# A change to a kernel

A Trainium2 kernel in raw Bass. Each change is traced through the code before it is run; then its result is given, and at the end why.

## The inputs

The reference program's inputs, by name, type and shape:

~~~text
x: float32 [50000, 64]
src: int32 [50000]
dst: int32 [50000]
edge_weight: float32 [50000]
edge_weight_n2: float32 [50000]
L0_gnn_W: float32 [64, 64]
L0_gnn_b: float32 [64]
L0_gnn_deg_coeff: float32 [2]
L0_gnn_coeff_param: float32 [3]
L0_gnn_scale_param: float32 [1]
L1_gnn_mW1: float32 [128, 128]
L1_gnn_mb1: float32 [128]
L1_gnn_mW2: float32 [128, 64]
L1_gnn_mb2: float32 [64]
L1_gnn_uW1: float32 [128, 128]
L1_gnn_ub1: float32 [128]
L1_gnn_uW2: float32 [128, 64]
L1_gnn_ub2: float32 [64]
~~~

## The kernel

This version passes the check below. Parts that the changes do not touch are left out, as marked.

~~~python
import concourse.bass as bass
from concourse import mybir
from contextlib import ExitStack
FP32 = mybir.dt.float32
INT32 = mybir.dt.int32
ALU = mybir.AluOpType
ACT = mybir.ActivationFunctionType
AX = mybir.AxisListType
P = 128
N = 50000
E = 50000
D = 64
DH = 128
R = 8
BLOCK = P * R
BLOCKS = -(-N // BLOCK)
LAST_BASE = N - BLOCK
SLOTS = 6
ROUNDS = BLOCKS // SLOTS
# ... lines 20 to 26 stand in the diff
LAST_T = TILES - FULL * P
REST = E - FULL * P * P
REST_T, REST_E = REST // P, REST % P
EPS_LN = 1e-5
EPS_SIM = 1e-8
assert BLOCKS % SLOTS == 1 and SLOTS % 2 == 0 and GROUPS % 2 == 0 and TILES * P >= E and REST_E > 0
class Steps:
    def __init__(self, eng, sem, start=0):
        self.eng, self.sem, self.n, self.made = eng, sem, start, 0
    def mark(self, ins):
        self.n = self.n + 1
        self.made += 1
        ins.then_inc(self.sem, 1)
    def wait(self):
        self.eng.wait_ge(self.sem, self.n)
    def link(self, ins):
        self.mark(ins)
# ... lines 44 to 57 stand in the diff
          mW1, mb1, mW2, mb2, uW1, ub1, uW2, ub2, out):
    ctx = ExitStack()
    with ctx:
        def sb(name, shape, dt=FP32):
            return ctx.enter_context(nc.sbuf_tensor(name, shape, dt))
        def table(name, shape):
            return nc.dram_tensor(name, shape, FP32, kind="Internal").ap()
        tabs = {name: table(name, [ROWS, D]) for name in ("wh", "x1")}
        tabs["h1_agg"] = table("h1_agg", [2 * ROWS, D])
        tabs["ends"] = table("ends", [2, TILES, P])
# ... lines 68 to 74 stand in the diff
            w_blk=sb("w_blk", [P, 2 * D]),
            b_rows=sb("b_rows", [1, R, D]),
            ones_row=sb("ones_row", [1, P]),
            mw1=sb("mw1", [P, DH]), mb1_col=sb("mb1_col", [P, 1]),
            mw2=sb("mw2", [P, D]), mb2_row=sb("mb2_row", [P, D]),
# ... lines 80 to 87 stand in the diff
                scale_param, mW1, mb1, mW2, mb2, uW1, ub1, uW2, ub2)
        node_phase0(nc, c, tabs, x)
        edge_phase(nc, c, tabs, layer=0)
        node_phase1(nc, c, tabs)
        edge_phase(nc, c, tabs, layer=1)
        node_phase2(nc, c, tabs, out)
def prepare(nc, c, tabs, src, dst, edge_weight, edge_weight_n2, W, b, deg_coeff, coeff_param,
            scale_param, mW1, mb1, mW2, mb2, uW1, ub1, uW2, ub2):
    with ExitStack() as ctx:
        def sb(name, shape, dt=FP32):
            return ctx.enter_context(nc.sbuf_tensor(name, shape, dt))
        def sem(name):
            return c["held"].enter_context(nc.semaphore(name))
# ... lines 101 to 106 stand in the diff
        soft = [sb(f"soft{i}", [P, TC + 1]) for i in range(3)]
        differ = sb("differ", [P, TC])
        dc = sb("dc", [P, 2])
        cp = sb("cp", [P, 3])
        cps = [sb(f"cps{i}", [P, 3]) for i in range(4)]
        pads_made, rows_loaded, consts_loaded = sem("pads_made"), sem("rows_loaded"), sem("consts_loaded")
        pool_steps, pool_made, dve_steps = sem("pool_steps"), sem("pool_made"), sem("dve_steps")
# ... lines 114 to 119 stand in the diff
            @block.sync
            def _(sp):
                sp.wait_ge(pads_made, 4)
                n = 0
# ... lines 124 to 133 left out
                sp.wait_ge(rows_ready, 1)
# ... lines 135 to 141 left out
            def _(act):
# ... lines 143 to 154 left out
                with nc.allow_non_contiguous_dma(reason="bias columns"):
                    for to, of in loads:
                        act.dma_start(to, of).then_inc(consts_loaded, 16)
# ... lines 158 to 162 left out
                nc.scalar.activation(soft[2][:], soft[1][:], ACT.Ln, bias=1.0).then_inc(soft_log, 1)
            @block.gpsimd
            def _(pool):
                steps = Steps(pool, pool_steps)
                for i in range(2):
                    nc.gpsimd.iota(rows_i[0:LAST_T, i, FULL, :], pattern=[[1, P]], base=N,
                                   channel_multiplier=0).then_inc(pads_made, 1)
                for i in range(2):
# ... lines 171 to 193 stand in the diff
                        q = P if ch < FULL else LAST_T
# ... lines 195 to 200 stand in the diff
                dve.wait_ge(rows_loaded, 12 * 16)
                for i in range(2):
                    steps.mark(nc.vector.tensor_copy(rows_f[:, i, 0:FULL, :], rows_i[:, i, 0:FULL, :]))
# ... lines 204 to 209 stand in the diff
                for i in range(2):
                    steps.mark(nc.vector.tensor_copy(flat(ef[:, i, 0:GROUPS, :]), c["bank"][i][:, 0:TC]))
                    steps.mark(nc.vector.tensor_copy(flat(c["edge_i"][0][:, i, 0:GROUPS, :]), c["bank"][i][:, 0:TC]))
                    steps.mark(nc.vector.tensor_scalar(flat(c["edge_i"][1][:, i, 0:GROUPS, :]), c["bank"][i][:, 0:TC],
                                                       2.0, None, ALU.mult))
                steps.mark(nc.vector.tensor_copy(adj[:], c["bank"][2][:, 0:TC]))
                dve.wait_ge(consts_loaded, 14 * 16)
                steps.mark(nc.vector.tensor_scalar(soft[0][:, 0:TC], c["bank"][3][:, 0:TC], dc[:, 0:1], dc[:, 1:2],
                                                   ALU.mult, ALU.add))
                steps.link(nc.vector.tensor_copy(soft[0][:, TC:TC + 1], deg[:, TC:TC + 1]))
                nc.vector.scalar_tensor_tensor(soft[2][:], soft[0][:], -1.0, soft[0][:], ALU.mult, ALU.max).then_inc(soft_in, 1)
                steps.link(nc.vector.tensor_reduce(cps[3][:, 0:1], cp[:], AX.X, ALU.max))
                nc.vector.tensor_scalar(cps[0][:], cp[:], cps[3][:, 0:1], None, ALU.subtract).then_inc(mix_in, 1)
# ... lines 223 to 227 left out
                steps.link(nc.vector.reciprocal(cps[3][:, 2:3], cps[3][:, 1:2]))
                steps.link(nc.vector.tensor_scalar(cps[2][:], cps[1][:], cps[3][:, 2:3], None, ALU.mult))
                dve.wait_ge(soft_log, 1)
                steps.link(nc.vector.scalar_tensor_tensor(soft[1][:], soft[0][:], 0.0, soft[2][:],
# ... lines 232 to 250 stand in the diff
    return (k * SLOTS + s) * BLOCK
def rows(a):
    return a.rearrange("p (r d) -> p r d", d=D)
def by_row(a):
    return a.unsqueeze(2).to_broadcast([P, R, D])
class Slots:
    def __init__(self, nc, c, ctx, tag):
        self.nc, self.ctx, self.tag, self.held = nc, ctx, tag, c["held"]
    def bufs(self, name, shape, n=SLOTS, dt=FP32):
        return [self.ctx.enter_context(self.nc.sbuf_tensor(f"{self.tag}_{name}{s}", shape, dt)) for s in range(n)]
    def sem(self, name):
        return self.held.enter_context(self.nc.semaphore(f"{self.tag}_{name}"))
    def sems(self, name, n=SLOTS):
        return [self.held.enter_context(self.nc.semaphore(f"{self.tag}_{name}{s}")) for s in range(n)]
class LayerNorm:
    def __init__(self, nc, c, slots, h):
        self.nc, self.c, self.h = nc, c, h
        self.x, self.xc, self.sq = (slots.bufs(n, [P, R * D]) for n in ("x", "xc", "sq"))
        self.total, self.mean, self.ssq, self.std, self.rstd = (
            slots.bufs(n, [P, R]) for n in ("total", "mean", "ssq", "std", "rstd"))
        self.x_in = slots.sems("x_in")
        (self.total_ready, self.mean_ready, self.xc_ready, self.sq_ready, self.ssq_ready,
         self.std_ready, self.rstd_ready, self.h_ready) = (
            slots.sem(n) for n in ("total_ready", "mean_ready", "xc_ready", "sq_ready", "ssq_ready",
                                    "std_ready", "rstd_ready", "h_ready"))
# ... lines 276 to 301 left out
    def dve_h(self, dve, s, k):
        dve.wait_ge(self.std_ready, count(s, k))
        self.nc.vector.reciprocal(self.rstd[s][:], self.std[s][:]).then_inc(self.rstd_ready, 1)
        dve.wait_ge(self.rstd_ready, count(s, k))
        self.nc.vector.scalar_tensor_tensor(self.h[s], rows(self.xc[s][:]), 0.0, by_row(self.rstd[s][:]),
                                            ALU.max, ALU.mult).then_inc(self.h_ready, 1)
def node_phase0(nc, c, tabs, x):
    with ExitStack() as ctx:
        slots = Slots(nc, c, ctx, "n0")
        h, hT, wh, x1 = (slots.bufs(n, [P, R * D]) for n in ("h", "hT", "wh", "x1"))
        ln = LayerNorm(nc, c, slots, [rows(a[:]) for a in h])
        stored = slots.sems("stored")
        turned, hT_ready, wh_done, wh_ready, x1_ready = (
            slots.sem(n) for n in ("turned", "hT_ready", "wh_done", "wh_ready", "x1_ready"))
        pads_stored = c["held"].enter_context(nc.semaphore("n0_pads_stored"))
        turn_bank, wh_bank = c["bank"][0:2], c["bank"][2:4]
        block = ctx.enter_context(nc.Block())
        @block.sync
        def _(sp):
            for name in ("wh", "x1"):
                sp.dma_start(tabs[name][N:ROWS, :], c["zeros"][:, 0:D]).then_inc(pads_stored, 16)
            sp.dma_start(rows_of(tabs["h1_agg"], 2 * N, 2), c["zeros"][:, 0:2 * D]).then_inc(pads_stored, 16)
            def store(s, k):
                sp.wait_ge(x1_ready, count(s, k))
                sp.wait_ge(wh_ready, count(s, k))
                base = base_of(s, k)
                if base is LAST_BASE:
                    sp.wait_ge(stored[SLOTS - 1], 32 * k)
                sp.dma_start(rows_of(tabs["wh"], base), wh[s][:]).then_inc(stored[s], 16)
                sp.dma_start(rows_of(tabs["x1"], base), x1[s][:]).then_inc(stored[s], 16)
            def load(s, k):
                if began(k):
                    sp.wait_ge(x1_ready, count(s, k, SLOTS))
                sp.dma_start(ln.x[s][:], rows_of(x, base_of(s, k))).then_inc(ln.x_in[s], 16)
            rounds_of_blocks(sp, [(-SLOTS, store), (0, load)])
            sp.wait_ge(pads_stored, 48)
            for s in range(SLOTS):
                sp.wait_ge(stored[s], 32 * (ROUNDS + (s == 0)))
# ... lines 340 to 353 left out
                nc.vector.scalar_tensor_tensor(x1[s][:], wh[s][:], c["mix"][:, 2:3], ln.x[s][:],
                                               ALU.mult, ALU.add).then_inc(x1_ready, 1)
# ... lines 356 to 387 left out
                nc.tensor.matmul(wh_bank[s % 2][:], c["ones_row"][:], c["b_rows"][:].rearrange("p r d -> p (r d)"), start=True, stop=False)
# ... lines 389 to 393 left out
def node_phase1(nc, c, tabs):
    with ExitStack() as ctx:
        slots = Slots(nc, c, ctx, "n1")
# ... lines 397 to 399 left out
        halves_zero = c["held"].enter_context(nc.semaphore("n1_halves_zero"))
        block = ctx.enter_context(nc.Block())
        @block.sync
        def _(sp):
# ... lines 404 to 411 left out
            def load(s, k):
                if began(k):
                    sp.wait_ge(ln.xc_ready, count(s, k, SLOTS))
                sp.dma_start(ln.x[s][:], rows_of(tabs["x1"], base_of(s, k))).then_inc(ln.x_in[s], 16)
            rounds_of_blocks(sp, [(1 - SLOTS, store), (0, load)])
            for s in range(SLOTS):
                sp.wait_ge(stored[s], 16 * (ROUNDS + (s == 0)))
# ... lines 419 to 427 left out
        def _(pool):
            for s in range(SLOTS):
                nc.gpsimd.memset(h_agg[s][:, :, 1, :], 0.0).then_inc(halves_zero, 1)
            rounds_of_blocks(pool, [(0, lambda s, k: ln.pool_centre(pool, s, k))])
        @block.scalar
# ... lines 433 to 644 stand in the diff
        H = BLOCK // 2
        x1, res = slots.bufs("x1", [P, R, D]), slots.bufs("res", [P, R, D])
        hs = slots.bufs("hs", [P, R, 2, D])
        hsT, hid = slots.bufs("hsT", [P, BLOCK], 2), slots.bufs("hid", [P, BLOCK], 2)
        x1_in, hs_in, stored = (slots.sems(n) for n in ("x1_in", "hs_in", "stored"))
        x1_biased, turned, low_ready, high_ready, hid_done, hid_ready, mlp_done, res_ready = (
            slots.sem(n) for n in ("x1_biased", "turned", "low_ready", "high_ready", "hid_done", "hid_ready",
                                   "mlp_done", "res_ready"))
        bank = c["bank"]
# ... lines 654 to 656 left out
        def _(sp):
            def store(s, k):
                sp.wait_ge(res_ready, count(s, k))
# ... lines 660 to 663 left out
            def load(s, k):
                if began(k):
                    sp.wait_ge(turned, count(s, k, SLOTS))
                    sp.wait_ge(res_ready, count(s, k, SLOTS))
                sp.dma_start(hs[s][:].rearrange("p r w d -> p (r w d)"),
                             rows_of(tabs["h1_agg"], 2 * base_of(s, k), 2 * R)).then_inc(hs_in[s], 16)
                sp.dma_start(x1[s][:].rearrange("p r d -> p (r d)"),
                             rows_of(tabs["x1"], base_of(s, k))).then_inc(x1_in[s], 16)
# ... lines 672 to 681 left out
        def earlier(eng, sem, s, k, per=1):
# ... lines 683 to 756 left out
~~~

## The check

Each version is built for the chip and then run in the instruction-level simulator with its race detector on. The run must end, and the outputs must be finite and agree with the reference within bounds. A version can fail by a data race, a semaphore race, a deadlock, NaN or inf, wrong values, a read of memory that it has not written, or a refusal by the build. The simulator fills memory that was never written with NaN and refuses most reads of bytes that still belong to an earlier tile.

## Change 1, to the kernel above

~~~diff
--- before.py
+++ after.py
@@ -20,7 +20,8 @@
 G = 4
 TILES = 392
 GROUPS = TILES // G
-GPAIRS = GROUPS // 2
+WK = 3
+WINDOW = P * WK
 ROWS = N + P
 CHUNKS = -(-TILES // P)
 FULL = CHUNKS - 1
@@ -44,14 +45,10 @@
         self.wait()
 def began(k):
     return not isinstance(k, int) or k > 0
-def rounds(eng, n, first=0):
-    yield first
-    with eng.Fori(first + 1, n) as k:
-        yield k
-def count(s, k, back=0):
-    return SLOTS * k + s + 1 - back
-def has(s, k, back):
-    return not isinstance(k, int) or count(s, k, back) > 0
+def count(s, k, back=0, slots=0):
+    return (slots or SLOTS) * k + s + 1 - back
+def has(s, k, back, slots=0):
+    return not isinstance(k, int) or count(s, k, back, slots) > 0
 def rows_of(tab, base, r=R):
     return tab[bass.ds(base, P * r), :].rearrange("(p r) d -> p (r d)", r=r)
 def build(nc, x, src, dst, edge_weight, edge_weight_n2, W, b, deg_coeff, coeff_param, scale_param,
@@ -68,7 +65,11 @@
         c = dict(
             held=ctx,
             ident=sb("ident", [P, P]),
-            upper=sb("upper", [P, P]),
+            not_before=sb("not_before", [P, G * P]),
+            near=sb("near", [1, 1], INT32),
+            first_i=sb("first_i", [1, TILES], INT32),
+            first_f=sb("first_f", [P, GROUPS, G]),
+            in_window=sb("in_window", [P, WK]),
             zeros=sb("zeros", [P, R * D]),
             eps_ln=sb("eps_ln", [P, 1]),
             trash=sb("trash", [P, G]),
@@ -80,8 +81,8 @@
             uw1=sb("uw1", [P, DH]), ub1_col=sb("ub1_col", [P, 1]),
             uw2=sb("uw2", [P, D]), ub2_row=sb("ub2_row", [P, D]),
             mix=sb("mix", [P, 3]),
-            edge_f=sb("edge_f", [P, 3, GROUPS + 2, G]),
-            edge_i=[sb(f"edge_i{layer}", [P, 2, GROUPS + 2, G], INT32) for layer in range(2)],
+            edge_f=sb("edge_f", [P, 3, GROUPS, G]),
+            edge_i=[sb(f"edge_i{layer}", [P, 2, GROUPS, G], INT32) for layer in range(2)],
             bank=[ctx.enter_context(nc.psum_tensor(f"bank{i}", [P, 512], FP32)) for i in range(8)],
         )
         prepare(nc, c, tabs, src, dst, edge_weight, edge_weight_n2, W, b, deg_coeff, coeff_param,
@@ -101,6 +102,12 @@
         rows_i = sb("rows_i", [P, 2, CHUNKS, P], INT32)
         rows_f = sb("rows_f", [P, 4, CHUNKS, P])
         trash_i = sb("trash_i", [P, G], INT32)
+        in_window_i = sb("in_window_i", [P, WK], INT32)
+        least, greatest, first, short = (sb(n, [P, CHUNKS]) for n in ("least", "greatest", "first", "short"))
+        below_n = sb("below_n", [P, CHUNKS, P])
+        ones_col = sb("ones_col", [P, 1])
+        first_row = sb("first_row", [1, TILES])
+        shorts = sb("shorts", [1, 1])
         TC = GROUPS * G
         adj = sb("adj", [P, TC])
         deg = sb("deg", [P, TC + 1])
@@ -114,6 +121,8 @@
         rows_ready, cols_done, soft_in, soft_exp, mix_in, mix_exp = (
             sem("rows_ready"), sem("cols_done"), sem("soft_in"), sem("soft_exp"), sem("mix_in"),
             sem("mix_exp"))
+        stats_clear, first_ready, first_done, first_row_ready, first_spread = (
+            sem("stats_clear"), sem("first_ready"), sem("first_done"), sem("first_row_ready"), sem("first_spread"))
         soft_log, cols_taken, ends_stored, blk_clear = (
             sem("soft_log"), sem("cols_taken"), sem("ends_stored"), sem("blk_clear"))
         with nc.Block() as block:
@@ -171,23 +180,25 @@
                     nc.gpsimd.memset(rows_f[0:LAST_T, 2 + i, FULL, :], 0.0).then_inc(pads_made, 1)
                 nc.gpsimd.memset(c["w_blk"][:], 0.0).then_inc(blk_clear, 1)
                 steps.mark(nc.gpsimd.memset(c["ident"][:], 0.0))
-                steps.mark(nc.gpsimd.memset(c["upper"][:], 1.0))
+                steps.mark(nc.gpsimd.memset(c["not_before"][:], 1.0))
+                for a, value in ((least, 0.0), (greatest, 0.0), (ones_col, 1.0)):
+                    nc.gpsimd.memset(a[:], value).then_inc(stats_clear, 1)
+                steps.mark(nc.gpsimd.iota(in_window_i[:], pattern=[[1, WK]], base=0, channel_multiplier=WK))
                 steps.link(nc.gpsimd.iota(trash_i[:], pattern=[[0, G]], base=N, channel_multiplier=1))
+                nc.gpsimd.memset(c["ones_row"][:], 1.0).then_inc(pool_made, 1)
                 nc.gpsimd.affine_select(out=c["ident"][:], in_=c["ident"][:], compare_op=ALU.not_equal,
                                         fill=1.0, base=0, pattern=[[-1, P]],
                                         channel_multiplier=1).then_inc(pool_made, 1)
-                nc.gpsimd.affine_select(out=c["upper"][:], in_=c["upper"][:], compare_op=ALU.is_ge,
-                                        fill=0.0, base=0, pattern=[[1, P]],
+                nc.gpsimd.affine_select(out=c["not_before"][:], in_=c["not_before"][:], compare_op=ALU.is_ge,
+                                        fill=0.0, base=0, pattern=[[1, G * P]],
                                         channel_multiplier=-1).then_inc(pool_made, 1)
                 nc.gpsimd.tensor_copy(c["trash"][:], trash_i[:]).then_inc(pool_made, 1)
+                nc.gpsimd.tensor_copy(c["in_window"][:], in_window_i[:]).then_inc(pool_made, 1)
                 nc.gpsimd.memset(c["zeros"][:], 0.0).then_inc(pool_made, 1)
-                nc.gpsimd.memset(c["ones_row"][:], 1.0).then_inc(pool_made, 1)
                 nc.gpsimd.memset(c["eps_ln"][:], EPS_LN).then_inc(pool_made, 1)
-                for layer in range(2):
-                    nc.gpsimd.memset(c["edge_i"][layer][:, :, GROUPS:GROUPS + 2, :], 0).then_inc(pool_made, 1)
             @block.tensor
             def _(pe):
-                pe.wait_ge(pool_made, 1)
+                pe.wait_ge(pool_made, 7)
                 pe.wait_ge(rows_ready, 1)
                 for i in range(4):
                     for ch in range(CHUNKS):
@@ -195,6 +206,17 @@
                         last = nc.tensor.transpose(c["bank"][i][:, ch * P:ch * P + q],
                                                    rows_f[0:q, i, ch, :], c["ident"][0:q, 0:q])
                     last.then_inc(cols_done, 1)
+                pe.wait_ge(first_ready, 1)
+                pe.wait_ge(stats_clear, 3)
+                for ch in range(CHUNKS):
+                    q = P if ch < FULL else LAST_T
+                    nc.tensor.transpose(c["bank"][4][0:1, ch * P:ch * P + q], first[0:q, ch:ch + 1],
+                                        c["ident"][0:q, 0:q])
+                nc.tensor.matmul(c["bank"][5][0:1, 0:CHUNKS], ones_col[:], short[:], start=True,
+                                 stop=True).then_inc(first_done, 1)
+                pe.wait_ge(first_row_ready, 1)
+                nc.tensor.matmul(c["bank"][6][:, 0:TC], c["ones_row"][:], first_row[:], start=True,
+                                 stop=True).then_inc(first_spread, 1)
             @block.vector
             def _(dve):
                 steps = Steps(dve, dve_steps)
@@ -204,6 +226,24 @@
                 steps.mark(nc.vector.tensor_copy(rows_f[0:LAST_T, 0, FULL, :], rows_i[0:LAST_T, 0, FULL, :]))
                 nc.vector.tensor_copy(rows_f[0:LAST_T, 1, FULL, :],
                                       rows_i[0:LAST_T, 1, FULL, :]).then_inc(rows_ready, 1)
+                steps.wait()
+                dve.wait_ge(rows_ready, 1)
+                dve.wait_ge(stats_clear, 3)
+                for q, ch in ((P, slice(0, FULL)), (LAST_T, slice(FULL, CHUNKS))):
+                    steps.mark(nc.vector.tensor_reduce(least[0:q, ch], rows_f[0:q, 1, ch, :], AX.X, ALU.min))
+                    steps.link(nc.vector.scalar_tensor_tensor(below_n[0:q, ch, :], rows_f[0:q, 1, ch, :], float(N),
+                                                              rows_f[0:q, 1, ch, :], ALU.is_lt, ALU.mult))
+                    steps.link(nc.vector.tensor_reduce(greatest[0:q, ch], below_n[0:q, ch, :], AX.X, ALU.max))
+                steps.link(nc.vector.tensor_scalar(first[:], least[:], float(ROWS - WINDOW), None, ALU.min))
+                steps.link(nc.vector.tensor_tensor(greatest[:], greatest[:], first[:], ALU.subtract))
+                nc.vector.tensor_scalar(short[:], greatest[:], WINDOW - 0.5, None, ALU.is_gt).then_inc(first_ready, 1)
+                dve.wait_ge(first_done, 1)
+                nc.vector.tensor_copy(first_row[:], c["bank"][4][0:1, 0:TC]).then_inc(first_row_ready, 1)
+                steps.mark(nc.vector.tensor_copy(c["first_i"][:], c["bank"][4][0:1, 0:TC]))
+                steps.link(nc.vector.tensor_reduce(shorts[:], c["bank"][5][0:1, 0:CHUNKS], AX.X, ALU.add))
+                steps.mark(nc.vector.tensor_scalar(c["near"][:], shorts[:], 0.5, None, ALU.is_lt))
+                dve.wait_ge(first_spread, 1)
+                steps.mark(nc.vector.tensor_copy(c["first_f"][:].rearrange("p g j -> p (g j)"), c["bank"][6][:, 0:TC]))
                 dve.wait_ge(cols_done, 4)
                 ef = c["edge_f"]
                 flat = lambda a: a.rearrange("p g j -> p (g j)")
@@ -232,19 +272,21 @@
                                                           ALU.max, ALU.add))
                 steps.mark(nc.vector.tensor_tensor(flat(ef[:, 2, 0:GROUPS, :]), adj[:], soft[1][:, 0:TC], ALU.mult))
                 steps.link(nc.vector.tensor_scalar(c["mix"][:], cps[2][:], soft[1][:, TC:TC + 1], None, ALU.mult))
-def rounds_of_blocks(eng, parts):
+def rounds_of_blocks(eng, parts, slots=0, blocks=0):
+    slots, blocks = slots or SLOTS, blocks or BLOCKS
+    full = blocks // slots
     def steps(k):
-        for j in range(SLOTS):
+        for j in range(slots):
             for offset, part in parts:
-                s, r = (j + offset) % SLOTS, k + (j + offset) // SLOTS
-                if not isinstance(k, int) or 0 <= r * SLOTS + s < BLOCKS:
+                s, r = (j + offset) % slots, k + (j + offset) // slots
+                if not isinstance(k, int) or 0 <= r * slots + s < blocks:
                     part(s, r)
     steps(0)
     steps(1)
-    with eng.Fori(2, ROUNDS) as k:
+    with eng.Fori(2, full) as k:
         steps(k)
-    steps(ROUNDS)
-    steps(ROUNDS + 1)
+    steps(full)
+    steps(full + 1)
 def base_of(s, k):
     if isinstance(k, int) and k * SLOTS + s == BLOCKS - 1:
         return LAST_BASE
@@ -433,212 +475,279 @@
         def _(act):
             rounds_of_blocks(act, [(-2, lambda s, k: ln.act_std(act, s, k)), (0, lambda s, k: ln.act_square(act, s, k))])
 def edge_phase(nc, c, tabs, layer):
-    gathered = tabs["wh"] if layer == 0 else tabs["h1_agg"]
-    added_to = tabs["x1"] if layer == 0 else tabs["h1_agg"]
-    OWNER = layer
-    L = f"e{layer}"
     with ExitStack() as ctx:
-        def two(name, shape, dt=FP32):
-            return [ctx.enter_context(nc.sbuf_tensor(f"{L}_{name}{s}", shape, dt)) for s in range(2)]
-        def pair(name):
-            return [c["held"].enter_context(nc.semaphore(f"{L}_{name}{s}")) for s in range(2)]
-        owners = two("owners", [P, G * P])
-        ids = two("ids", [P, 2, G], INT32)
-        ef = two("ef", [P, 3, G])
-        ends = two("ends", [P, G, 2, D])
-        same = two("same", [P, G, P])
-        later = two("later", [P, G])
-        to_trash = two("to_trash", [P, 3, G])
-        to = two("to", [P, G], INT32)
-        msgs = two("msgs", [P, G, D])
-        sums = two("sums", [P, G, D])
-        if layer == 0:
-            prod, sq = two("prod", [P, G, D]), two("sq", [P, G, 2, D])
-            dot, norm2, norm = two("dot", [P, G]), two("norm2", [P, G, 2]), two("norm", [P, G, 2])
-            small = two("small", [P, 7, G])
-        else:
-            endsT, hid = two("endsT", [P, G * P]), two("hid", [P, G * P])
-        owners_in, same_ready, ids_ready, gathers_in, to_ready, msgs_ready = (
-            pair(n) for n in ("owners_in", "same_ready", "ids_ready", "gathers_in", "to_ready", "msgs_ready"))
-        summed, sums_ready, added = (pair(n) for n in ("summed", "sums_ready", "added"))
-        if layer == 0:
-            sq_ready, norm2_ready, norm_ready = (pair(n) for n in ("sq_ready", "norm2_ready", "norm_ready"))
-        else:
-            turned, endsT_ready, hid_done, hid_ready, mlp_done = (
-                pair(n) for n in ("turned", "endsT_ready", "hid_done", "hid_ready", "mlp_done"))
-        steps_sem = c["held"].enter_context(nc.semaphore(f"{L}_steps"))
-        waited = c["held"].enter_context(nc.semaphore(f"{L}_waited"))
-        bank = c["bank"]
+        slots = Slots(nc, c, ctx, f"e{layer}")
+        t = EdgeBuffers(slots, layer)
         block = ctx.enter_context(nc.Block())
+        def both_ways(eng, program):
+            near = eng.value_load(c["near"][0:1, 0:1], min_val=0, max_val=1)
+            with eng.If(near > 0):
+                program(True)
+            with eng.Else():
+                program(False)
         @block.sync
         def _(sp):
-            for k in rounds(sp, GPAIRS):
-                for s in range(2):
-                    if began(k):
-                        sp.wait_ge(same_ready[s], k)
-                    numbers = tabs["ends"][OWNER, bass.ds((2 * k + s) * G, G), :].rearrange("t e -> (t e)")
-                    sp.dma_start(owners[s][:], numbers.partition_broadcast(P)).then_inc(owners_in[s], 16)
+            both_ways(sp, lambda near: edge_loads(nc, sp, c, tabs, t, layer, near))
         @block.gpsimd
         def _(pool):
-            def gathers(s, j):
-                for w in range(2):
-                    at = w if layer == 0 else 1 - w
-                    pool.indirect_dma_start(
-                        out=ends[s][:, j, at, :], out_offset=None, in_=gathered,
-                        in_offset=bass.IndirectOffsetOnAxis(ap=ids[s][:, w, j:j + 1], axis=0),
-                    ).then_inc(gathers_in[s], 16)
-            def scatter(s, k, j):
-                if j:
-                    pool.wait_ge(added[s], 16 * G * k + 16 * j)
-                elif s:
-                    pool.wait_ge(added[0], 16 * G * (k + 1))
-                elif began(k):
-                    pool.wait_ge(added[1], 16 * G * k)
-                pool.sem_inc(waited, 1)
-                pool.indirect_dma_start(
-                    out=added_to, out_offset=bass.IndirectOffsetOnAxis(ap=to[s][:, j:j + 1], axis=0),
-                    in_=sums[s][:, j, :], in_offset=None, compute_op=ALU.add).then_inc(added[s], 16)
-            for s in range(2):
-                pool.wait_ge(ids_ready[s], 1)
-                for j in range(G):
-                    gathers(s, j)
-            for k in rounds(pool, GPAIRS, 1):
-                for s in range(2):
-                    pool.wait_ge(ids_ready[s], k + 1)
-                    pool.wait_ge(to_ready[s], k)
-                    pool.wait_ge(sums_ready[s], k)
-                    pool.sem_inc(waited, 1)
-                    for j in range(G):
-                        gathers(s, j)
-                        scatter(s, k - 1, j)
-            for s in range(2):
-                pool.wait_ge(to_ready[s], GPAIRS)
-                pool.wait_ge(sums_ready[s], GPAIRS)
-                for j in range(G):
-                    scatter(s, GPAIRS - 1, j)
-            pool.wait_ge(added[1], 16 * G * GPAIRS)
+            both_ways(pool, lambda near: edge_pool(nc, pool, c, tabs, t, layer, near))
         @block.vector
         def _(dve):
-            for s in range(2):
-                nc.vector.tensor_copy(ids[s][:], c["edge_i"][layer][:, :, s, :]).then_inc(ids_ready[s], 1)
-            def unit(s, k, steps):
-                group = 2 * k + s
-                if began(k):
-                    dve.wait_ge(to_ready[s], k)
-                steps.link(nc.vector.tensor_copy(
-                    ef[s][:], c["edge_f"][:, :, bass.ds(group, 1), :].rearrange("p w a j -> p w (a j)")))
-                owner = ef[s][:, OWNER, :]
-                dve.wait_ge(owners_in[s], 16 * (k + 1))
-                if began(k):
-                    dve.wait_ge(summed[s], k)
-                for j in range(G):
-                    last = nc.vector.scalar_tensor_tensor(
-                        same[s][:, j, :], owners[s][:, j * P:(j + 1) * P], ef[s][:, OWNER, j:j + 1],
-                        c["upper"][:], ALU.is_equal, ALU.mult, accum_out=later[s][:, j:j + 1])
-                    if j < G - 1:
-                        steps.mark(last)
-                last.then_inc(same_ready[s], 1)
-                steps.link(nc.vector.tensor_tensor(to_trash[s][:, 0, :], c["trash"][:], owner, ALU.subtract))
-                dve.wait_ge(gathers_in[s], 2 * 16 * G * (k + 1))
-                nc.vector.tensor_copy(
-                    ids[s][:], c["edge_i"][layer][:, :, bass.ds(group + 2, 1), :].rearrange("p w a j -> p w (a j)"),
-                ).then_inc(ids_ready[s], 1)
-                if layer == 0:
-                    a = small[s]
-                    steps.link(nc.vector.tensor_tensor(prod[s][:], ends[s][:, :, 0, :], ends[s][:, :, 1, :], ALU.mult))
-                    steps.mark(nc.vector.tensor_reduce(dot[s][:], prod[s][:], AX.X, ALU.add))
-                    dve.wait_ge(sq_ready[s], k + 1)
-                    nc.vector.tensor_reduce(norm2[s][:], sq[s][:], AX.X, ALU.add).then_inc(norm2_ready[s], 1)
-                    dve.wait_ge(norm_ready[s], k + 1)
-                    steps.link(nc.vector.tensor_tensor(a[:, 0, :], norm[s][:, :, 0], norm[s][:, :, 1], ALU.mult))
-                    steps.link(nc.vector.tensor_scalar(a[:, 1, :], a[:, 0, :], EPS_SIM, None, ALU.max))
-                    steps.link(nc.vector.reciprocal(a[:, 2, :], a[:, 1, :]))
-                    steps.link(nc.vector.tensor_tensor(a[:, 3, :], dot[s][:], a[:, 2, :], ALU.mult))
-                    steps.mark(nc.vector.tensor_scalar(a[:, 4, :], a[:, 3, :], 0.0, c["mix"][:, 0:1], ALU.max, ALU.mult))
-                    steps.link(nc.vector.tensor_scalar(a[:, 5, :], a[:, 3, :], 0.0, c["mix"][:, 1:2], ALU.min, ALU.mult))
-                    steps.link(nc.vector.tensor_tensor(a[:, 6, :], a[:, 4, :], a[:, 5, :], ALU.add))
-                    steps.link(nc.vector.tensor_tensor(a[:, 0, :], a[:, 6, :], ef[s][:, 2, :], ALU.mult))
-                    nc.vector.tensor_tensor(msgs[s][:], ends[s][:, :, 1, :],
-                                            a[:, 0, :].unsqueeze(2).to_broadcast([P, G, D]),
-                                            ALU.mult).then_inc(msgs_ready[s], 1)
-                else:
-                    dve.wait_ge(mlp_done[s], k + 1)
-                    nc.vector.tensor_tensor(msgs[s][:], bank[4 + s][:, 0:G * D].rearrange("p (j d) -> p j d", d=D),
-                                            c["mb2_row"][:, :].unsqueeze(1).to_broadcast([P, G, D]),
-                                            ALU.add).then_inc(msgs_ready[s], 1)
-                dve.wait_ge(same_ready[s], k + 1)
-                steps.link(nc.vector.scalar_tensor_tensor(to_trash[s][:, 1, :], later[s][:], 1.5, to_trash[s][:, 0, :],
-                                                          ALU.is_gt, ALU.mult))
-                if began(k):
-                    dve.wait_ge(added[s], 16 * G * k)
-                if layer == 0:
-                    nc.vector.tensor_tensor(to[s][:], to_trash[s][:, 1, :], owner, ALU.add).then_inc(to_ready[s], 1)
-                else:
-                    steps.link(nc.vector.tensor_tensor(to_trash[s][:, 2, :], to_trash[s][:, 1, :], owner, ALU.add))
-                    nc.vector.tensor_scalar(to[s][:], to_trash[s][:, 2, :], 2.0, 1.0, ALU.mult,
-                                            ALU.add).then_inc(to_ready[s], 1)
-            per = 2 * (1 + (G - 1) + 1 + (10 if layer == 0 else 1) + 1)
-            for k in rounds(dve, GPAIRS):
-                steps = Steps(dve, steps_sem, k * per)
-                for s in range(2):
-                    unit(s, k, steps)
-                assert steps.made == per, (steps.made, per)
+            both_ways(dve, lambda near: edge_vector(nc, dve, c, t, layer, near))
         @block.scalar
         def _(act):
-            def unit(s, k):
-                if layer == 0:
-                    act.wait_ge(gathers_in[s], 2 * 16 * G * (k + 1))
-                    nc.scalar.activation(sq[s][:], ends[s][:], ACT.Square).then_inc(sq_ready[s], 1)
-                    act.wait_ge(norm2_ready[s], k + 1)
-                    nc.scalar.activation(norm[s][:], norm2[s][:], ACT.Sqrt).then_inc(norm_ready[s], 1)
-                else:
-                    act.wait_ge(turned[s], k + 1)
-                    nc.scalar.copy(endsT[s][:], bank[s][:]).then_inc(endsT_ready[s], 1)
-                    act.wait_ge(hid_done[s], k + 1)
-                    nc.scalar.activation(hid[s][:], bank[2 + s][:], ACT.Relu,
-                                         bias=c["mb1_col"][:, 0:1]).then_inc(hid_ready[s], 1)
-                act.wait_ge(summed[s], k + 1)
-                if began(k):
-                    act.wait_ge(added[s], 16 * G * k)
-                nc.scalar.copy(sums[s][:].rearrange("p j d -> p (j d)"),
-                               bank[6 + s][:, 0:G * D]).then_inc(sums_ready[s], 1)
-            for k in rounds(act, GPAIRS):
-                for s in range(2):
-                    unit(s, k)
+            both_ways(act, lambda near: edge_scalar(nc, act, c, t, layer, near))
         @block.tensor
         def _(pe):
-            def unit(s, k):
-                if layer == 1:
-                    pe.wait_ge(gathers_in[s], 2 * 16 * G * (k + 1))
-                    if began(k):
-                        pe.wait_ge(endsT_ready[s], k)
-                    for j in range(G):
-                        last = nc.tensor.transpose(bank[s][:, j * P:(j + 1) * P],
-                                                   ends[s][:, j].rearrange("p w d -> p (w d)"), c["ident"][:])
-                    last.then_inc(turned[s], 1)
-                    pe.wait_ge(endsT_ready[s], k + 1)
-                    if began(k):
-                        pe.wait_ge(hid_ready[s], k)
-                    nc.tensor.matmul(bank[2 + s][:], c["mw1"][:], endsT[s][:], start=True,
-                                     stop=True).then_inc(hid_done[s], 1)
-                    pe.wait_ge(hid_ready[s], k + 1)
-                    if began(k):
-                        pe.wait_ge(msgs_ready[s], k)
-                    for j in range(G):
-                        last = nc.tensor.matmul(bank[4 + s][:, j * D:(j + 1) * D], hid[s][:, j * P:(j + 1) * P],
-                                                c["mw2"][:], start=True, stop=True)
-                    last.then_inc(mlp_done[s], 1)
-                pe.wait_ge(same_ready[s], k + 1)
-                pe.wait_ge(msgs_ready[s], k + 1)
-                if began(k):
-                    pe.wait_ge(sums_ready[s], k)
-                for j in range(G):
-                    last = nc.tensor.matmul(bank[6 + s][:, j * D:(j + 1) * D], same[s][:, j, :], msgs[s][:, j, :],
-                                            start=True, stop=True)
-                last.then_inc(summed[s], 1)
-            for k in rounds(pe, GPAIRS):
-                for s in range(2):
-                    unit(s, k)
+            both_ways(pe, lambda near: edge_tensor(nc, pe, c, t, layer, near))
+class EdgeBuffers:
+    def __init__(self, slots, layer):
+        def bufs(name, shape, dt=FP32):
+            return slots.bufs(name, shape, 2, dt)
+        self.src_at = layer
+        self.dst_at = 1 - layer
+        self.owners = bufs("owners", [P, G * P])
+        self.targets = bufs("targets", [P, G * P]) if layer == 0 else self.owners
+        self.window = bufs("window", [P, G, WK, D])
+        self.window_row = bufs("window_row", [P, G, WK])
+        self.onehot = bufs("onehot", [P, G, WK, P])
+        self.ids = bufs("ids", [P, 2, G], INT32)
+        self.ef = bufs("ef", [P, 3, G])
+        self.ends = bufs("ends", [P, G, 2, D])
+        self.same = bufs("same", [P, G * (G + 1) // 2, P])
+        self.later = bufs("later", [P, G])
+        self.trashed = bufs("trashed", [P, 3, G])
+        self.to = bufs("to", [P, G], INT32)
+        self.msgs, self.sums = bufs("msgs", [P, G, D]), bufs("sums", [P, G, D])
+        if layer == 0:
+            self.prod, self.sq = bufs("prod", [P, G, D]), bufs("sq", [P, G, 2, D])
+            self.dot, self.norm2, self.norm = bufs("dot", [P, G]), bufs("norm2", [P, G, 2]), bufs("norm", [P, G, 2])
+            self.small = bufs("small", [P, 7, G])
+        else:
+            self.endsT, self.hid = bufs("endsT", [P, G * P]), bufs("hid", [P, G * P])
+        self.owners_in, self.targets_in, self.window_in, self.gathered, self.added = (
+            slots.sems(n, 2) for n in ("owners_in", "targets_in", "window_in", "gathered", "added"))
+        (self.onehot_ready, self.found, self.found_ready, self.same_ready, self.ids_ready, self.to_ready,
+         self.msgs_ready, self.summed, self.sums_ready, self.steps, self.waited, self.row_ready) = (
+            slots.sem(n) for n in ("onehot_ready", "found", "found_ready", "same_ready", "ids_ready", "to_ready",
+                                   "msgs_ready", "summed", "sums_ready", "steps", "waited", "row_ready"))
+        if layer == 0:
+            self.sq_ready, self.norm2_ready, self.norm_ready = (
+                slots.sem(n) for n in ("sq_ready", "norm2_ready", "norm_ready"))
+        else:
+            self.turned, self.endsT_ready, self.hid_done, self.hid_ready, self.mlp_done = (
+                slots.sem(n) for n in ("turned", "endsT_ready", "hid_done", "hid_ready", "mlp_done"))
+        self.ends_used = self.msgs_ready if layer == 0 else self.turned
+    def all_gathered(self, eng, s, k, near):
+        eng.wait_ge(self.gathered[s], 16 * G * (1 if near else 2) * (k + 1))
+def same_block(j, i):
+    return j * G - j * (j - 1) // 2 + (i - j)
+def edge_loads(nc, sp, c, tabs, t, layer, near):
+    def numbers(s, k, end):
+        return tabs["ends"][end, bass.ds((2 * k + s) * G, G), :].rearrange("t e -> (t e)").partition_broadcast(P)
+    def load(s, k):
+        if has(s, k, 2, 2):
+            sp.wait_ge(t.same_ready, count(s, k, 2, 2))
+            if near:
+                sp.wait_ge(t.onehot_ready, count(s, k, 2, 2))
+        sp.dma_start(t.owners[s][:], numbers(s, k, layer)).then_inc(t.owners_in[s], 16)
+        if not near:
+            return
+        if layer == 0:
+            sp.dma_start(t.targets[s][:], numbers(s, k, 1)).then_inc(t.targets_in[s], 16)
+        if has(s, k, 2, 2):
+            sp.wait_ge(t.found, count(s, k, 2, 2))
+        for j in range(G):
+            first = sp.value_load(c["first_i"][0:1, bass.ds((2 * k + s) * G + j, 1)], min_val=0,
+                                  max_val=ROWS - WINDOW)
+            if layer == 0:
+                rows = tabs["wh"][bass.ds(first, WINDOW), :].rearrange("(p w) d -> p w d", w=WK)
+            else:
+                rows = tabs["h1_agg"].rearrange("(n w) d -> n w d", w=2)[bass.ds(first, WINDOW), 0, :].rearrange(
+                    "(p w) d -> p w d", w=WK)
+            sp.dma_start(t.window[s][:, j], rows).then_inc(t.window_in[s], 16)
+    rounds_of_blocks(sp, [(0, load)], 2, GROUPS)
+def edge_pool(nc, pool, c, tabs, t, layer, near):
+    gathered_tab = tabs["wh"] if layer == 0 else tabs["h1_agg"]
+    added_tab = tabs["x1"] if layer == 0 else tabs["h1_agg"]
+    def gather(s, k):
+        pool.wait_ge(t.ids_ready, count(s, k, 0, 2))
+        if has(s, k, 2, 2):
+            pool.wait_ge(t.ends_used, count(s, k, 2, 2))
+        pool.sem_inc(t.waited, 1)
+        for j in range(G):
+            for end, at in ((0, t.src_at), (1, t.dst_at))[:1 if near else 2]:
+                pool.indirect_dma_start(
+                    out=t.ends[s][:, j, at, :], out_offset=None, in_=gathered_tab,
+                    in_offset=bass.IndirectOffsetOnAxis(ap=t.ids[s][:, end, j:j + 1], axis=0),
+                ).then_inc(t.gathered[s], 16)
+    def scatter(s, k):
+        pool.wait_ge(t.to_ready, count(s, k, 0, 2))
+        pool.wait_ge(t.sums_ready, count(s, k, 0, 2))
+        if s:
+            pool.wait_ge(t.added[0], 16 * G * (k + 1))
+        elif began(k):
+            pool.wait_ge(t.added[1], 16 * G * k)
+        pool.sem_inc(t.waited, 1)
+        for j in range(G):
+            pool.indirect_dma_start(
+                out=added_tab, out_offset=bass.IndirectOffsetOnAxis(ap=t.to[s][:, j:j + 1], axis=0),
+                in_=t.sums[s][:, j, :], in_offset=None, compute_op=ALU.add).then_inc(t.added[s], 16)
+    rounds_of_blocks(pool, [(0, gather), (-2, scatter)], 2, GROUPS)
+    pool.wait_ge(t.added[1], 16 * G * (GROUPS // 2))
+def edge_vector(nc, dve, c, t, layer, near):
+    own_steps = G + (12 if layer == 0 else 3)
+    def of_group(a, s, k):
+        return a[:, :, bass.ds(2 * k + s, 1), :].rearrange("p w a j -> p w (a j)")
+    def ahead(s, k):
+        if has(s, k, 2, 2):
+            t.all_gathered(dve, s, k - 1, near)
+        nc.vector.tensor_copy(t.ids[s][:], of_group(c["edge_i"][layer], s, k)).then_inc(t.ids_ready, 1)
+        if not near:
+            return
+        group = c["first_f"][:, bass.ds(2 * k + s, 1), :].rearrange("p a j -> p (a j)")
+        nc.vector.tensor_tensor(
+            t.window_row[s][:], group.unsqueeze(2).to_broadcast([P, G, WK]),
+            c["in_window"][:, :].unsqueeze(1).to_broadcast([P, G, WK]), ALU.add).then_inc(t.row_ready, 1)
+        dve.wait_ge(t.row_ready, count(s, k, 0, 2))
+        dve.wait_ge((t.targets_in if layer == 0 else t.owners_in)[s], 16 * (k + 1))
+        if has(s, k, 2, 2):
+            dve.wait_ge(t.found, count(s, k, 2, 2))
+        nc.vector.tensor_tensor(
+            t.onehot[s][:], t.targets[s][:].rearrange("p (j e) -> p j e", e=P).unsqueeze(2).to_broadcast([P, G, WK, P]),
+            t.window_row[s][:].unsqueeze(3).to_broadcast([P, G, WK, P]), ALU.is_equal).then_inc(t.onehot_ready, 1)
+    def main(s, k):
+        steps = Steps(dve, t.steps, own_steps * (count(s, k, 0, 2) - 1))
+        if has(s, k, 2, 2):
+            dve.wait_ge(t.to_ready, count(s, k, 2, 2))
+        steps.link(nc.vector.tensor_copy(t.ef[s][:], of_group(c["edge_f"], s, k)))
+        owner = t.ef[s][:, layer, :]
+        dve.wait_ge(t.owners_in[s], 16 * (k + 1))
+        if has(s, k, 2, 2):
+            dve.wait_ge(t.summed, count(s, k, 2, 2))
+        for j in range(G):
+            n = (G - j) * P
+            last = nc.vector.scalar_tensor_tensor(
+                t.same[s][:, same_block(j, j):same_block(j, G - 1) + 1, :].rearrange("p b i -> p (b i)"),
+                t.owners[s][:, j * P:], owner[:, j:j + 1], c["not_before"][:, 0:n],
+                ALU.is_equal, ALU.mult, accum_out=t.later[s][:, j:j + 1])
+            if j < G - 1:
+                steps.mark(last)
+        last.then_inc(t.same_ready, 1)
+        steps.mark(nc.vector.tensor_tensor(t.trashed[s][:, 0, :], c["trash"][:], owner, ALU.subtract))
+        if layer == 0:
+            a = t.small[s]
+            t.all_gathered(dve, s, k, near)
+            if near:
+                dve.wait_ge(t.found_ready, count(s, k, 0, 2))
+            steps.link(nc.vector.tensor_tensor(t.prod[s][:], t.ends[s][:, :, 0, :], t.ends[s][:, :, 1, :], ALU.mult))
+            steps.mark(nc.vector.tensor_reduce(t.dot[s][:], t.prod[s][:], AX.X, ALU.add))
+            dve.wait_ge(t.sq_ready, count(s, k, 0, 2))
+            nc.vector.tensor_reduce(t.norm2[s][:], t.sq[s][:], AX.X, ALU.add).then_inc(t.norm2_ready, 1)
+            dve.wait_ge(t.norm_ready, count(s, k, 0, 2))
+            steps.link(nc.vector.tensor_tensor(a[:, 0, :], t.norm[s][:, :, 0], t.norm[s][:, :, 1], ALU.mult))
+            steps.link(nc.vector.tensor_scalar(a[:, 1, :], a[:, 0, :], EPS_SIM, None, ALU.max))
+            steps.link(nc.vector.reciprocal(a[:, 2, :], a[:, 1, :]))
+            steps.link(nc.vector.tensor_tensor(a[:, 3, :], t.dot[s][:], a[:, 2, :], ALU.mult))
+            steps.mark(nc.vector.tensor_scalar(a[:, 4, :], a[:, 3, :], 0.0, c["mix"][:, 0:1], ALU.max, ALU.mult))
+            steps.link(nc.vector.tensor_scalar(a[:, 5, :], a[:, 3, :], 0.0, c["mix"][:, 1:2], ALU.min, ALU.mult))
+            steps.link(nc.vector.tensor_tensor(a[:, 6, :], a[:, 4, :], a[:, 5, :], ALU.add))
+            steps.link(nc.vector.tensor_tensor(a[:, 0, :], a[:, 6, :], t.ef[s][:, 2, :], ALU.mult))
+            nc.vector.tensor_tensor(t.msgs[s][:], t.ends[s][:, :, 1, :], a[:, 0, :].unsqueeze(2).to_broadcast([P, G, D]),
+                                    ALU.mult).then_inc(t.msgs_ready, 1)
+        else:
+            dve.wait_ge(t.mlp_done, count(s, k, 0, 2))
+            nc.vector.tensor_tensor(t.msgs[s][:], c["bank"][4 + s][:, 0:G * D].rearrange("p (j d) -> p j d", d=D),
+                                    c["mb2_row"][:, :].unsqueeze(1).to_broadcast([P, G, D]),
+                                    ALU.add).then_inc(t.msgs_ready, 1)
+        dve.wait_ge(t.same_ready, count(s, k, 0, 2))
+        steps.wait()
+        steps.link(nc.vector.scalar_tensor_tensor(t.trashed[s][:, 1, :], t.later[s][:], 1.5, t.trashed[s][:, 0, :],
+                                                  ALU.is_gt, ALU.mult))
+        if has(s, k, 2, 2):
+            dve.wait_ge(t.added[s], 16 * G * k)
+        if layer == 0:
+            nc.vector.tensor_tensor(t.to[s][:], t.trashed[s][:, 1, :], owner, ALU.add).then_inc(t.to_ready, 1)
+        else:
+            steps.link(nc.vector.tensor_tensor(t.trashed[s][:, 2, :], t.trashed[s][:, 1, :], owner, ALU.add))
+            nc.vector.tensor_scalar(t.to[s][:], t.trashed[s][:, 2, :], 2.0, 1.0, ALU.mult,
+                                    ALU.add).then_inc(t.to_ready, 1)
+        assert steps.made == own_steps, steps.made
+    rounds_of_blocks(dve, [(0, ahead), (-1, main)], 2, GROUPS)
+def edge_scalar(nc, act, c, t, layer, near):
+    bank = c["bank"]
+    def found(s, k):
+        act.wait_ge(t.found, count(s, k, 0, 2))
+        if has(s, k, 2, 2):
+            act.wait_ge(t.ends_used, count(s, k, 2, 2))
+        nc.scalar.copy(t.ends[s][:, :, t.dst_at, :],
+                       bank[1][:, 0:G * D].rearrange("p (j d) -> p j d", d=D)).then_inc(t.found_ready, 1)
+    def main(s, k):
+        if layer == 0:
+            t.all_gathered(act, s, k, near)
+            if near:
+                act.wait_ge(t.found_ready, count(s, k, 0, 2))
+            if has(s, k, 2, 2):
+                act.wait_ge(t.norm2_ready, count(s, k, 2, 2))
+            nc.scalar.activation(t.sq[s][:], t.ends[s][:], ACT.Square).then_inc(t.sq_ready, 1)
+            act.wait_ge(t.norm2_ready, count(s, k, 0, 2))
+            nc.scalar.activation(t.norm[s][:], t.norm2[s][:], ACT.Sqrt).then_inc(t.norm_ready, 1)
+        else:
+            act.wait_ge(t.turned, count(s, k, 0, 2))
+            nc.scalar.copy(t.endsT[s][:], bank[0][:]).then_inc(t.endsT_ready, 1)
+            act.wait_ge(t.hid_done, count(s, k, 0, 2))
+            nc.scalar.activation(t.hid[s][:], bank[2 + s][:], ACT.Relu,
+                                 bias=c["mb1_col"][:, 0:1]).then_inc(t.hid_ready, 1)
+        act.wait_ge(t.summed, count(s, k, 0, 2))
+        if has(s, k, 2, 2):
+            act.wait_ge(t.added[s], 16 * G * k)
+        nc.scalar.copy(t.sums[s][:].rearrange("p j d -> p (j d)"), bank[6 + s][:, 0:G * D]).then_inc(t.sums_ready, 1)
+    rounds_of_blocks(act, [(0, found)] * near + [(-1, main)], 2, GROUPS)
+def edge_tensor(nc, pe, c, t, layer, near):
+    bank = c["bank"]
+    def find(s, k):
+        pe.wait_ge(t.onehot_ready, count(s, k, 0, 2))
+        pe.wait_ge(t.window_in[s], 16 * G * (k + 1))
+        if has(s, k, 1, 2):
+            pe.wait_ge(t.found_ready, count(s, k, 1, 2))
+        for j in range(G):
+            for w in range(WK):
+                last = nc.tensor.matmul(bank[1][:, j * D:(j + 1) * D], t.onehot[s][:, j, w, :], t.window[s][:, j, w, :],
+                                        start=w == 0, stop=w == WK - 1)
+        last.then_inc(t.found, 1)
+    def main(s, k):
+        if layer == 1:
+            t.all_gathered(pe, s, k, near)
+            if near:
+                pe.wait_ge(t.found_ready, count(s, k, 0, 2))
+            if has(s, k, 1, 2):
+                pe.wait_ge(t.endsT_ready, count(s, k, 1, 2))
+            for j in range(G):
+                last = nc.tensor.transpose(bank[0][:, j * P:(j + 1) * P],
+                                           t.ends[s][:, j].rearrange("p w d -> p (w d)"), c["ident"][:])
+            last.then_inc(t.turned, 1)
+            pe.wait_ge(t.endsT_ready, count(s, k, 0, 2))
+            if has(s, k, 2, 2):
+                pe.wait_ge(t.hid_ready, count(s, k, 2, 2))
+            nc.tensor.matmul(bank[2 + s][:], c["mw1"][:], t.endsT[s][:], start=True,
+                             stop=True).then_inc(t.hid_done, 1)
+            pe.wait_ge(t.hid_ready, count(s, k, 0, 2))
+            if has(s, k, 2, 2):
+                pe.wait_ge(t.msgs_ready, count(s, k, 2, 2))
+            for j in range(G):
+                last = nc.tensor.matmul(bank[4 + s][:, j * D:(j + 1) * D], t.hid[s][:, j * P:(j + 1) * P],
+                                        c["mw2"][:], start=True, stop=True)
+            last.then_inc(t.mlp_done, 1)
+        pe.wait_ge(t.same_ready, count(s, k, 0, 2))
+        pe.wait_ge(t.msgs_ready, count(s, k, 0, 2))
+        if has(s, k, 2, 2):
+            pe.wait_ge(t.sums_ready, count(s, k, 2, 2))
+        for i in range(G):
+            for j in range(i + 1):
+                last = nc.tensor.matmul(bank[6 + s][:, i * D:(i + 1) * D], t.same[s][:, same_block(j, i), :],
+                                        t.msgs[s][:, j, :], start=j == 0, stop=j == i)
+        last.then_inc(t.summed, 1)
+    rounds_of_blocks(pe, [(0, find)] * near + [(-1, main)], 2, GROUPS)
 def node_phase2(nc, c, tabs, out):
     with ExitStack() as ctx:
         slots = Slots(nc, c, ctx, "n2")
~~~

### Trace

1. Hunks in order.
 - Constants: `GPAIRS` goes; `WK = 3`, `WINDOW = 384` come.
 - `rounds` goes; `count` and `has` gain `slots`.
 - Tables: `not_before`, `near`, `first_i`, `first_f`, `in_window`; `edge_f` and `edge_i` lose two groups.
 - `prepare`: `least`, `greatest`, `first`, `short`, `below_n`, banks 4 to 6, five semaphores, new order of `pool_made`.
 - `rounds_of_blocks` takes `slots`, `blocks`.
 - Edge phase: two variants chosen by `near`, window loads, one-hot matmuls in bank 1, transposes in bank 0 alone, ten `same` blocks, four scatters without a wait between them.

2. Is the constant memory ready for PE? Pool now increments `pool_made` for ones_row, ident, not_before, trash, in_window, zeros, eps_ln: exactly 7, and PE does `pe.wait_ge(pool_made, 7)`. `steps.link` on `trash_i` waits for every earlier Pool step, `in_window_i` and `not_before` included. Closed.

3. Are the statistics written in full? CHUNKS = 4, FULL = 3, LAST_T = 8. The memsets cover `least` and `greatest`, and `stats_clear >= 3` precedes the reduces. The slices are [128,3,128] and [8,1,128]. Unused partitions give first = 0 and span 0. A padding tile has least at or above 50000, first = 49744, greatest = 0, so its span is negative and not short. Each dependent step is linked.

4. Does the row of firsts cover TC? Transposes of [q,1] write [1,q] into bank 4 at 0, 128, 256 and 384, with q = 128, 128, 128, 8: 392 columns = TC. Bank 5 receives [1,4], bank 6 [128,392], under 512. The Trainium skill's TensorE page states that matmuls complete in order, so `first_done` on the last covers the transposes. `first_row_ready` guards the K = 1 matmul. `first_i`, `near` and `first_f` are marked before later links that wait on their counts.

5. Loop trips: blocks = 98, slots = 2, full = 49. Trips 0 and 1 are unrolled, Fori covers 2 to 48. At k = 49 offset 0 names 98 and 99, which are skipped; offset -1 names (1,48) = 97; offset -2 names 96 and 97. All 98 groups run in each part, and `edge_f` needs no padding groups.

6. Step counts in `edge_vector`, layer 0: ef 1, same marks 3, trashed 1, prod 1, dot 1, four links, one mark, three links, final link 1 = 16 = 4 + 12. Layer 1: 1 + 3 + 1 + 1 + 1 = 7 = 4 + 3. The assertion holds.

7. Can the engines deadlock? For middle trip k, DVE runs ahead(0,k), main(1,k-1), ahead(1,k), main(0,k). ahead(0,k) needs gathers (0,k-1), issued one trip earlier, and loads that need `same_ready` 2k-1, set by main(0,k-1). PE find(0,k) needs `found_ready` 2k, from ACT found(1,k-1) in the trip before. ACT found(0,k) needs `ends_used` 2k-1, already reached in either layer. Pool gather(0,k) needs `ids_ready` 2k+1 and scatter(0,k-1) needs results of main(0,k-1). The chain always points backward, and the last trips only drop parts.

8. Buffer reuse. `onehot` and `window` wait on `found`; bank 1 on `found_ready` one unit back; bank 0 on `endsT_ready` one unit back; banks 2+s, 4+s and 6+s on two units back. `window_row` is rewritten after main(s,k-1), which follows `found_ready` and hence its one-hot. `to` and `sums` wait for added[s] = 64k. `ends` waits for `msgs_ready` or `turned`, and `msgs_ready` follows `sq_ready`. All close.

9. Values of the window path. Partition p, slot w holds row first + 3p + w, and `in_window` is 3p + w. The `onehot` input has three free dimensions (j, w with step 0, e). Pads outside the window find zero. The largest window ends at 49744 + 383 = 50127, the last of ROWS. `src_at` and `dst_at` match the old order. The layer 1 window reads even rows; scatters write 2·node + 1, so they are disjoint.

10. Sums over a group: `same_block(0,0..3)` = 0..3, (1,1..3) = 4..6, (2,2..3) = 7, 8, and (3,3) = 9. `not_before` keeps e' >= e in the diagonal block and everything in later blocks. The last occurrence of an owner within 512 edges holds the whole sum; earlier ones have `later` > 1.5 and go to trash. Real owners are therefore unique over the four scatters.

11. Are the trash rows unique too? `iota(trash_i[:], pattern=[[0, G]], base=N, channel_multiplier=1)` gives N + p for every j. The removed scatter had `pool.wait_ge(added[s], 16 * G * k + 16 * j)` before each j > 0. The new loop waits once, then issues j = 0..3 back to back with `compute_op=ALU.add`. Two edges trashed at equal partition in different tiles of a group add to the same row N + p.

12. Does this occur for certain? 50000 = 390·128 + 80. Group 97 holds tiles 388 to 391. Tile 390 has pads in partitions 80 to 127, tile 391 is all pads; the printed iota numbers pads N + e. The earlier pad is trashed to N + p, the later has owner N + p. Thus for p = 80 to 127, j = 2 and j = 3 both accumulate into x1 row N + p in layer 0, and row 2(N + p) + 1 in layer 1. Under sorted dst, layer 1 collides this way in ordinary groups too.

13. Does issue on one queue order them? The DMA page of the Trainium skill says two DMAs on the same engine are not ordered, and that accumulates to the same bytes must wait for the earlier semaphore. Nothing between j = 2 and j = 3 waits. The trash contents are never consumed, so results stay right, yet the accesses overlap and are unordered.

14. Would a detector see it? In the preceding version layer 1 gathers and scatters on `h1_agg` were in flight together on even and odd rows and passed, which fits comparison by actual row, or no comparison of indirect rows at all. In the first case step 12 is reported.

15. Weighing: synchronisation, values and shapes trace clean; register use by `value_load` cannot be totalled. The one fault is the overlap of unordered accumulating scatters in trash rows, certain in group 97. The forecast is a data race, with doubt only over whether indirect rows are compared.

Verdict before the run: it fails with a data race (chance of passing: 42 in 100).

### Result

The version failed with a data race.

~~~text
RaceCondition: Single-core race (core 0)
READ(x1) without proper synchronization with prior op WRITE(x1) that updates e0_added0 to 912, but this READ only waited on e0_added0 >= 896. Both are SDMA packets (numbered per (queue, engine) ring, over the whole run, in the order their producers registered them): prior is packet #236 on SWDGE queue 0 (qPoolDynamic) engine 7; current is packet #237 on SWDGE queue 0 (qPoolDynamic) engine 7: same ring (engine 7), but no packet from #236 up to (not including) #237 carries DMB, and a bit on the later packet itself orders nothing before it. Remedy: DMB on the earlier packet (or one between them)  [cut]
Prior Instruction I-2023 :  PL DMACopy out=[dt.float32@x1_set:[[64, 50128], [1, 64]]] in=[dt.float32@e0_sums0_set:[[256, 128], [1, 64]], dt.int32@e0_to0_set:[[4, 128], [1, 1]], R[Pool_last_index_2021]] queue=qPoolDynamic mode=Copy oob_is_err=True cce_op=AluOpType.add single_packet=False ant_dge_precooked=False  update:S[e0_added0]+=16
Current Instruction I-2026 :  PL DMACopy out=[dt.float32@x1_set:[[64, 50128], [1, 64]]] in=[dt.float32@e0_sums0_set+64:[[256, 128], [1, 64]], dt.int32@e0_to0_set+1:[[4, 128], [1, 1]], R[Pool_last_index_2024]] queue=qPoolDynamic mode=Copy oob_is_err=True cce_op=AluOpType.add single_packet=False ant_dge_precooked=False  update:S[e0_added0]+=16
~~~

## Trying a fix

Steps 11 to 13 found it: `e0_added0` 896 is 16·G·14, so the packets of j = 0 and j = 1 in group 28 meet in a trash row of `x1`. Each scatter needs its predecessor's full count; distinct trash rows would need larger tables. The message is cut.

~~~diff
--- before.py
+++ after.py
@@ -589,6 +589,8 @@
         elif began(k):
             pool.wait_ge(t.added[1], 16 * G * k)
-        pool.sem_inc(t.waited, 1)
         for j in range(G):
+            if j:
+                pool.wait_ge(t.added[s], 16 * G * k + 16 * j)
+            pool.sem_inc(t.waited, 1)
             pool.indirect_dma_start(
                 out=added_tab, out_offset=bass.IndirectOffsetOnAxis(ap=t.to[s][:, j:j + 1], axis=0),
~~~

Every accumulate now starts after the previous one has landed, in both layers and both variants. The waits ask only for increments of scatters already issued, so they cannot deadlock, and the last counts stay 16·G·(k + 1). The remaining risk is a fault behind this one, above all the layer 1 window loads on `h1_agg` beside scatters to odd rows, where the comparison might cover whole ranges. That leaves a pass likely. Chance of passing: 75 in 100.

The patched version passed the check.

The run bears out the missing wait. The message names no row; that the two scatters met in a trash row follows from step 10, by which real owners are unique in a group. None of layer 1's accesses to `h1_agg` is reported; the patched version was not run on a chip. The patch cures the fault and keeps the rest of the change. It gives up the four scatters in flight together, also where their rows differ. The other place to mend is `trash_i`, with a row of its own for each j and larger tables.

## Why change 1 failed

The rule is in the message and in the Trainium skill's DMA page: an accumulate to the same bytes must wait for the earlier DMA's semaphore. Before the change, the wait `pool.wait_ge(added[s], 16 * G * k + 16 * j)` protected these lines. With it, one trash row per partition could serve every j. On a chip an addition could be lost, but only in trash rows that feed no output, so by the code only the checker objects (not run).

The trace in hindsight. The forecast was right. Steps 11 and 13 decided it: one trash row per partition for all j, and no wait between the scatters.

Step 14 is false in "In the first case step 12 is reported". The report comes from group 28, ahead of group 97. Step 12's collision is real by the code, but was not reached; the wait in the patched version orders that pair too.

The failing run speaks to the open doubt: scatters of trips 0 to 13 were just as unordered and drew no report, which fits a comparison of the actual rows of indirect DMAs. Step 12's remark on sorted dst in layer 1 rested on unprinted data.

To carry over. When waits between accumulating indirect scatters are removed, check that every row they name is distinct across the whole unwaited batch, dump rows and padding rows included.
